# A change to a kernel

A Trainium2 kernel in raw Bass. Each change is traced through the code before it is run; then its result is given, and at the end why.

## The inputs

The reference program's inputs, by name, type and shape:

~~~text
x: float32 [64, 128, 128]
adj: float32 [64, 128, 128]
L0_gnn_w_se: float32 [3, 128]
L0_gnn_b_se: float32 [3]
L0_gnn_conv1_w: float32 [128, 128, 1]
L0_gnn_bn1_g: float32 [128]
L0_gnn_bn1_b: float32 [128]
L0_gnn_bn1_m: float32 [128]
L0_gnn_bn1_v: float32 [128]
L0_gnn_conv2_w: float32 [128, 128, 17]
L0_gnn_bn2_g: float32 [128]
L0_gnn_bn2_b: float32 [128]
L0_gnn_bn2_m: float32 [128]
L0_gnn_bn2_v: float32 [128]
L0_gnn_w_msg: float32 [128, 128]
L0_gnn_b_msg: float32 [128]
L0_gnn_w_ih: float32 [384, 256]
L0_gnn_b_ih: float32 [384]
L0_gnn_w_hh: float32 [384, 128]
L0_gnn_b_hh: float32 [384]
L1_gnn_weight: float32 [128, 128]
L1_gnn_bias: float32 [128]
~~~

## The kernel

This version passes the check below. Parts that the changes do not touch are left out, as marked.

~~~python
import concourse.bass as bass
from concourse import mybir
from contextlib import ExitStack
F32 = mybir.dt.float32
F32R = mybir.dt.float32r
ALU = mybir.AluOpType
ACT = mybir.ActivationFunctionType
AX = mybir.AxisListType
B, N, D = 64, 128, 128
GG = 4
W = GG * N
NG = B // GG
CG = 2 * GG
NS = NG // 2
TAPS = 17
PH = 4
QN = N // PH
QP = QN + 4
EPS = 1e-5
S = 3
MS = D + S
MP = MS + 1
SR = 4 * (S + 1)
XRING, ARING = 8, 6
V_G1, V_B1, V_M1, V_V1, V_G2, V_B2, V_M2, V_V2, V_IR, V_IZ, V_IN, V_HR, V_HZ, V_HN = range(14)
V_MASK = 14
NV = V_MASK + GG
A0, A1, A2, A3, T16, M22, M12, M32, M21, M23 = 0, 4, 8, 12, 16, 17, 21, 25, 29, 33
NW = 37
X12, X21, X32, X23, X11, X31, X13, X33, X22 = range(9)
def gnn_kernel(nc, x_in, adj_in, vec_in, early_in, conv_in, gate_in, late_in, bias_in, out):
    ctx = ExitStack()
    with ctx:
        def sb(name, shape, dt=F32):
            return ctx.enter_context(nc.sbuf_tensor(name, shape, dt))
        def pb(name, width=512):
            return ctx.enter_context(nc.psum_tensor(name, [128, width], F32))
        def sem(name):
            return ctx.enter_context(nc.semaphore(name))
# ... lines 40 to 47 left out
        conv = work[:, 0:NW * D]
        conv_hi = sb("conv_hi", [128, NW * D], F32R)
        conv_lo = sb("conv_lo", [128, NW * D], F32R)
        gate = x_ring[:].rearrange("p s w -> p (s w)")[:, 5 * W:5 * W + 9 * D]
        gate_hi = sb("gate_hi", [128, 9 * D], F32R)
        gate_lo = sb("gate_lo", [128, 9 * D], F32R)
# ... lines 54 to 56 left out
        late = sb("late", [128, 2 * D])
# ... lines 58 to 90 left out
        xc_hi = sb("xc_hi", [128, PH, CG, QN], F32R)
        xc_lo = sb("xc_lo", [128, PH, CG, QN], F32R)
        sq = sb("sq", [128, GG, S])
        sv = sb("sv", [128, GG, S + 1])
        svx = sb("svx", [128, GG, 2, S + 1], F32R)
        pair = sb("pair", [128, 2, GG, 2, 2, S + 1])
        left = sb("left", [128, N], F32R)
        right = sb("right", [128, GG, N], F32R)
        att = [sb(f"att{i}", [128, W])[:] for i in range(2)]
        msg = [sb(f"msg{i}", [128, W])[:] for i in range(2)]
        def piece(i):
            return work[:, i * W:(i + 1) * W]
# ... lines 103 to 106 left out
        h2 = [piece(8), piece(9)]
# ... lines 108 to 112 left out
        pF, pH, pP, pQ = pb("pF"), pb("pH"), pb("pP"), pb("pQ")
# ... lines 114 to 116 left out
        ms = pNR[:].rearrange("p (g v) -> p g v", g=GG)
# ... lines 118 to 120 left out
        vec_loaded, early_loaded, conv_loaded, gate_loaded, late_loaded, bias_loaded = map(
            sem, ("vec_loaded", "early_loaded", "conv_loaded", "gate_loaded", "late_loaded", "bias_loaded"))
# ... lines 123 to 125 left out
            sem, ("ident_zero", "ident_set", "pads_set", "ones_set", "rows_zero"))
        early_rounded, early_split, gate_rounded, gate_split, bias_rounded, bias_split = map(
            sem, ("early_rounded", "early_split", "gate_rounded", "gate_split", "bias_rounded", "bias_split"))
        wsum_set, w_rounded, w_split = map(sem, ("wsum_set", "w_rounded", "w_split"))
        st1_set, mv1_set, ve1_set, rs1_set, nb1_set, hn_set = map(
            sem, ("st1_set", "mv1_set", "ve1_set", "rs1_set", "nb1_set", "hn_set"))
        hT_placed, hhi_set, hT_set, hlo_set = map(sem, ("hT_placed", "hhi_set", "hT_set", "hlo_set"))
        conv1_done, c1_set, pre_set, cxhi_set, cxlo_set = map(
            sem, ("conv1_done", "c1_set", "pre_set", "cxhi_set", "cxlo_set"))
        ms_done, s_set, sq_set, sv_set, svhi_set, svlo_set, pair_set, turned, left_set, right_set = map(
            sem, ("ms_done", "s_set", "sq_set", "sv_set", "svhi_set", "svlo_set", "pair_set", "turned",
                  "left_set", "right_set"))
        dist_done, exp_set, att_set, msg_set, nmp_done, nhi_set, nlo_set = map(
            sem, ("dist_done", "exp_set", "att_set", "msg_set", "nmp_done", "nhi_set", "nlo_set"))
        f_done = [sem(f"f{i}_done") for i in range(1, 6)]
        s1_set, s32_set, t_set, sumE_set, sumO_set, sum_half = map(
            sem, ("s1_set", "s32_set", "t_set", "sumE_set", "sumO_set", "sum_half"))
# ... lines 143 to 149 left out
        def have(eng, s, n):
            if n > 0:
                eng.wait_ge(s, n)
# ... lines 153 to 158 left out
        def half(pair_of, g):
            return pair_of[(g // 2) % 2][:, (g % 2) * W:(g % 2 + 1) * W]
        def graph(t, j):
            return t[:, j * N:(j + 1) * N]
        def turn_bank(g):
            return pI if g == 1 else pF
        def conv1_bank(g):
            return pQ if g == 1 else pH
        def rows_bank(g):
            return (pZ, pI)[g] if g < 2 else pF
        def dist_bank(g):
            return rows_bank(g) if g < 2 else (pH if g % 2 else pF)
        def z_bank(g):
            return pQ if g % 2 else pZ
        def taps(n, first=0):
            return slice(first * D, (first + n) * D)
        W_PARTS = (taps(5, T16), taps(8, M12), taps(8, M21), taps(8, A0), taps(8, A2))
        W_SUMS = (2, 2, 3, 0, 0)
        CX_PARTS = ((X22, X22 + 1), (X12, X21 + 1), (X32, X23 + 1), (X11, X31 + 1), (X13, X33 + 1))
        CX_PRES = (0, 1, 2, 4, 5)
        CX_FILLS = (0, 1, 2, 4, 4)
# ... lines 180 to 183 left out
        def _(sp):
            def load_x(g):
                sp.dma_start(xs(g), x_in[:, g * W:(g + 1) * W]).then_inc(x_loaded[g % XRING], 16)
            def load_adj(g):
                sp.dma_start(adjs(g), adj_in[:, g * W:(g + 1) * W]).then_inc(adj_loaded[g % ARING], 16)
            load_x(0)
            sp.dma_start(early[:], early_in).then_inc(early_loaded, 16)
            load_x(1)
            sp.dma_start(conv[:, 0:TAPS * D], conv_in).then_inc(conv_loaded, 16)
            sp.dma_start(bias_raw, bias_in).then_inc(bias_loaded, 16)
            load_x(2)
            load_x(3)
            load_adj(0)
            load_adj(1)
            sp.dma_start(gate, gate_in).then_inc(gate_loaded, 16)
            load_adj(2)
            load_adj(3)
            load_x(4)
            for g in range(4, ARING):
                load_adj(g)
            sp.wait_ge(gate_split, 1)
            for g in range(5, XRING):
                load_x(g)
# ... lines 207 to 218 left out
        def _(pe):
# ... lines 220 to 223 left out
            def product(acc, side, x, weights):
                for j, w in enumerate(weights):
                    last = split_product(acc[:, side * CG * QN:(side + 1) * CG * QN],
                                         conv_hi[:, w * D:(w + 1) * D], conv_lo[:, w * D:(w + 1) * D],
                                         cx_hi[:, x, :, j:j + QN], cx_lo[:, x, :, j:j + QN],
                                         start=j == 0, stop=j == len(weights) - 1)
                return last
            def four(first, more=False):
                return list(range(first, first + 4)) + ([T16] if more else [])
# ... lines 233 to 235 left out
            def keep_clock(n):
                for _ in range(n):
                    pe.matmul(pP[:, 0:N], ident[:], ident[:], start=True, stop=True)
            def x_turn(g):
                have(pe, hn_set, g + 1)
                if g % 2 == 0:
                    have(pe, nlo_set, g if g > 2 else 0)
                    have(pe, hlo_set, 1 if g == 2 else 0)
                elif g > 1:
                    have(pe, hlo_set, g)
                for j in range(GG):
                    last = pe.transpose(graph(turn_bank(g), j), graph(hn[g % 2], j), ident[:])
                last.then_inc(hT_placed, 1)
            def conv1(g):
                if g == 0:
                    pe.wait_ge(early_split, 1)
                have(pe, hlo_set, g + 1)
                if g % 2 == 0:
                    have(pe, x1_set, g - 3)
                if g > 1:
                    have(pe, c1_set, g)
                split_product(conv1_bank(g)[:], early_hi[:], early_lo[:], half(h_hi, g), half(h_lo, g), True, True)\
                    .then_inc(conv1_done, 1)
# ... lines 259 to 273 left out
            def rows_turn(g):
                have(pe, pair_set, g + 1)
                if g % 2 == 0 and g > 1:
                    have(pe, hlo_set, g + 2)
                elif g > 1:
                    have(pe, exp_set, g)
                pe.transpose(rows_bank(g)[:, 0:N], pair[:].rearrange("p s g x y v -> p (s g x y v)"), ident[:])\
                  .then_inc(turned, 1)
            def distances(g):
                have(pe, left_set, g + 1)
                have(pe, right_set, g + 1)
                if g % 2 and g > 1:
                    have(pe, c1_set, g + 1)
                pe.matmul(dist_bank(g)[:], left[:], right[:].rearrange("r g n -> r (g n)"),
                          start=True, stop=True).then_inc(dist_done, 1)
            def neighbour_sums(g):
# ... lines 290 to 294 left out
                elif g > 1:
                    have(pe, nlo_set, g)
                for j in range(GG):
                    last = pe.matmul(graph(rows_bank(g), j), graph(msg[g % 2], j), graph(att[g % 2], j), start=True, stop=True)
                last.then_inc(nmp_done, 1)
            def gates_h(g):
                if g == 0:
                    pe.wait_ge(gate_split, 1)
                if g % 2 == 0:
                    have(pe, msg_set, min(g + 4, NG))
# ... lines 305 to 314 left out
            def gates_n(g):
                have(pe, nlo_set, g + 1)
                gate_part(pR, 1, 0, half(n_hi, g), half(n_lo, g), False, False)
                gate_part(z_bank(g)[:], 1, 1, half(n_hi, g), half(n_lo, g), False, False)
                if g % 2:
                    have(pe, v_set, g)
                else:
                    have(pe, out_set, g)
                gate_part(pI[:], 1, 2, half(n_hi, g), half(n_lo, g), True, False)
            def gates_c(g):
                have(pe, xclo_set, g + 2 - g % 2)
                j = slice(g % 2 * GG, (g % 2 + 1) * GG)
                m_hi = xc_hi[:, :, j].rearrange("p k g m -> p g k m")
                m_lo = xc_lo[:, :, j].rearrange("p k g m -> p g k m")
                gate_part(pR, 0, 0, m_hi, m_lo, False, True).then_inc(r_done, 1)
                gate_part(pI[:], 0, 2, m_hi, m_lo, False, True).then_inc(i_done, 1)
                gate_part(z_bank(g)[:], 0, 1, m_hi, m_lo, False, True).then_inc(z_done, 1)
# ... lines 332 to 355 left out
                last.then_inc(l1_done, 1)
            def opening():
                pe.wait_ge(ident_set, 1)
                keep_clock(17)
                x_turn(0)
                x_turn(1)
                keep_clock(9)
                conv1(0)
                conv1(1)
                messages(0)
                pe.wait_ge(w_split, 1)
                pe.wait_ge(cxlo_set, 1)
                product(pP, 0, X22, four(M22, True))
                messages(1)
                rows_turn(0)
                pe.wait_ge(w_split, 2)
                pe.wait_ge(cxlo_set, 2)
                product(pP, 1, X12, four(M12, True)).then_inc(f_done[0], 1)
                distances(0)
                rows_turn(1)
                pe.wait_ge(w_split, 3)
                product(pQ, 0, X21, four(M21, True))
                x_turn(2)
                distances(1)
                neighbour_sums(0)
                pe.wait_ge(cxlo_set, 3)
                product(pQ, 1, X23, four(M23)).then_inc(f_done[1], 1)
                conv1(2)
                messages(2)
                x_turn(3)
                neighbour_sums(1)
                pe.wait_ge(s1_set, 1)
                product(pP, 0, X32, four(M32)).then_inc(f_done[2], 1)
                conv1(3)
                messages(3)
                pe.wait_ge(w_split, 5)
                pe.wait_ge(cxlo_set, 5)
                pe.wait_ge(t_set, 1)
                product(pQ, 0, X11, four(A0, True))
                rows_turn(2)
                product(pQ, 1, X13, four(A2)).then_inc(f_done[3], 1)
                distances(2)
                pe.wait_ge(s32_set, 1)
                rows_turn(3)
                product(pP, 0, X31, four(A1))
                distances(3)
                neighbour_sums(2)
                product(pP, 1, X33, four(A3)).then_inc(f_done[4], 1)
                neighbour_sums(3)
                for g in range(2):
                    gates_h(g)
                    gates_n(g)
                    gates_c(g)
            def step(t):
                a, b, p, q, pp, qq = 2 * t + 2, 2 * t + 3, 2 * t, 2 * t + 1, 2 * t - 2, 2 * t - 1
                front, middle = t + 1 < NS, t < NS
# ... lines 412 to 470 left out
        def _(act):
            def split_hi(t, k):
                have(act, c1_set if k == 0 else pre_set, 2 * t + 2 if k == 0 else 5 * t + CX_PRES[k])
                have(act, f_done[CX_FILLS[k]], t)
                act.activation(cx_hi[:, CX_PARTS[k][0]:CX_PARTS[k][1]], cx_source(k), ACT.Copy).then_inc(cxhi_set, 1)
            def round_w(k):
                have(act, wsum_set, W_SUMS[k])
                act.activation(conv_hi[:, W_PARTS[k]], conv[:, W_PARTS[k]], ACT.Copy).then_inc(w_rounded, 1)
            def first(g):
                have(act, nb1_set, g // 2)
                have(act, hT_placed, g - 1)
                for j in range(GG):
                    i = (g % 2) * GG + j
                    last = act.activation(graph(hn[g % 2], j), xs(g, j), ACT.Identity, bias=nb1[:, i:i + 1],
                                          scale=rs1[:, i:i + 1])
                last.then_inc(hn_set, 1)
            def hidden(g):
                have(act, hT_placed, g + 1)
                act.activation(half(h_hi, g), turn_bank(g)[:], ACT.Relu).then_inc(hhi_set, 1)
                have(act, zh_set, g - 3)
                act.activation(half(hT, g), turn_bank(g)[:], ACT.Relu).then_inc(hT_set, 1)
            def conv1_out(g):
                if g == 0:
                    act.wait_ge(pads_set, 1)
                    act.wait_ge(vecs_set, 1)
# ... lines 496 to 502 left out
                               bias=bn_b[:, 0:1], scale=bn_a[:, 0:1]).then_inc(c1_set, 1)
            def messages(g):
                have(act, s_set, g + 1)
                have(act, nmp_done, g - 1)
                act.activation(msg[g % 2].rearrange("p (g d) -> p g d", g=GG), ms[:, :, 0:D], ACT.Relu)\
                   .then_inc(msg_set, 1)
            def left_rows(g):
                have(act, turned, g + 1)
                have(act, dist_done, g)
                if g == 0:
                    act.wait_ge(rows_zero, 2)
                act.activation(left[0:GG * SR, :], rows_bank(g)[0:GG * SR, 0:N], ACT.Copy).then_inc(left_set, 1)
            def decay(g):
                have(act, dist_done, g + 1)
                have(act, nmp_done, g - 1)
                act.activation(att[g % 2], dist_bank(g)[:], ACT.Exp, scale=-1.0).then_inc(exp_set, 1)
            def sums_hi(g):
                have(act, nmp_done, g + 1)
                act.activation(half(n_hi, g), rows_bank(g)[:], ACT.Copy).then_inc(nhi_set, 1)
# ... lines 522 to 530 left out
            def conv_round(t, e):
                have(act, ct_set, 2 * t + e + 1)
                act.activation(xc_hi[:, 2 * e:2 * e + 2], base[e][:], ACT.Relu).then_inc(xchi_set, 1)
            def hidden_gate(g):
                have(act, hidden_done, g + 1)
                have(act, oT_set, g - 1)
                act.activation(cand[g % 2], pN, ACT.Identity, bias=hn_b[:, 0:1], scale=0.5).then_inc(ghn_set, 1)
            def reset_gate(g):
                have(act, r_done, g + 1)
                have(act, rh_set, g)
                act.activation(tr, pR, ACT.Tanh, bias=rz_b[:, 0:1], scale=0.5).then_inc(tr_set, 1)
            def update_gate(g):
                have(act, z_done, g + 1)
                have(act, zn_set, g)
                act.activation(tz, z_bank(g)[:], ACT.Tanh, bias=rz_b[:, 1:2], scale=0.5).then_inc(tz_set, 1)
            def candidate(g):
                have(act, v_set, g + 1)
                act.activation(cand[g % 2], cand[g % 2], ACT.Tanh, bias=vec[:, V_IN:V_IN + 1], scale=1.0)\
                   .then_inc(nn_set, 1)
            def scaled_first(t):
                have(act, f_done[0], t + 1)
                have(act, sumE_set, t)
                act.activation(s22[:], pP[:, 0:CG * QN], ACT.Identity, bias=bn_half[:, 0:1], scale=bn_a[:, 1:2])
                act.activation(s12[:], pP[:, CG * QN:2 * CG * QN], ACT.Identity, bias=bn_half[:, 0:1],
                               scale=bn_a[:, 1:2]).then_inc(s1_set, 1)
            def scaled_third(t):
                have(act, f_done[2], t + 1)
                have(act, sumO_set, t)
                act.activation(s32[:], pP[:, 0:CG * QN], ACT.Identity, bias=bn_half[:, 0:1],
                               scale=bn_a[:, 1:2]).then_inc(s32_set, 1)
            def gates(t):
# ... lines 562 to 568 left out
                reset_gate(p)
                candidate(p)
                update_gate(p)
                if t == 0:
                    first(4)
                    first(5)
                hidden_gate(q)
                reset_gate(q)
                update_gate(q)
            def opening():
                act.dma_start(vec[:], vec_in).then_inc(vec_loaded, 16)
                act.dma_start(late[:], late_in).then_inc(late_loaded, 16)
                act.wait_ge(half_set, 1)
                act.activation(warm[:], neg_half[:, 0:1], ACT.Tanh)
                act.wait_ge(early_loaded, 16)
                act.activation(early_hi[:], early[:, 0:D], ACT.Copy).then_inc(early_rounded, 1)
                hidden(0)
                hidden(1)
                act.wait_ge(bias_loaded, 16)
                act.activation(bias_r[:], bias_raw, ACT.Copy).then_inc(bias_rounded, 1)
                conv1_out(0)
                round_w(0)
                conv1_out(1)
                split_hi(0, 0)
                messages(0)
                round_w(1)
                split_hi(0, 1)
                left_rows(0)
                messages(1)
                round_w(2)
                decay(0)
                split_hi(0, 2)
                left_rows(1)
                first(2)
                first(3)
                scaled_first(0)
                round_w(3)
                hidden(2)
                decay(1)
                round_w(4)
                sums_hi(0)
                conv1_out(2)
                hidden(3)
                split_hi(0, 3)
                split_hi(0, 4)
                messages(2)
                sums_hi(1)
                act.wait_ge(gate_loaded, 16)
                act.activation(gate_hi[:], gate, ACT.Copy).then_inc(gate_rounded, 1)
                scaled_third(0)
                conv1_out(3)
                messages(3)
                left_rows(2)
                decay(2)
                left_rows(3)
                split_hi(1, 0)
                split_hi(1, 1)
                decay(3)
                sums_hi(2)
                split_hi(1, 2)
                sums_hi(3)
                gates(0)
            def step(t):
                a, b, pp, qq = 2 * t + 2, 2 * t + 3, 2 * t - 2, 2 * t - 1
                front, middle = t + 1 < NS, t < NS
# ... lines 634 to 692 left out
        def _(dve):
# ... lines 694 to 708 left out
            def shift1(groups):
                n = (groups[-1] + 1) if groups[0] < 2 else groups[-1] // 2 + 2
                lane = slice(groups[0] % 2 * GG, (groups[-1] % 2 + 1) * GG)
                dve.wait_ge(rs1_set, n)
                dve.scalar_tensor_tensor(nb1[:, lane], mv1[:, lane, 0], -1.0, rs1[:, lane], ALU.mult, ALU.mult)\
                   .then_inc(nb1_set, 1)
            def apply1(g):
                dve.wait_ge(rs1_set, g + 1)
                for j in range(GG):
                    i = g * GG + j
                    last = dve.tensor_scalar(graph(hn[g], j), xs(g, j), mv1[:, i, 0:1], rs1[:, i:i + 1],
                                             ALU.subtract, ALU.mult)
                last.then_inc(hn_set, 1)
            def hidden_lo(g):
                have(dve, hT_set, g + 1)
                have(dve, hidden_done, g - 3)
                dve.scalar_tensor_tensor(half(h_lo, g), turn_bank(g)[:], 0.0, half(h_hi, g).bitcast(F32), ALU.max, ALU.subtract)\
                   .then_inc(hlo_set, 1)
            def pairs(g):
                halves = svx[:].bitcast(F32)
                rows = pair[:].rearrange("p s g x y v -> p s (g x) y v")
                of_x = halves.rearrange("p g x v -> p (g x) v")
                have(dve, ms_done, g + 1)
                dve.tensor_copy(sv[:, :, 0:S], ms[:, :, D:MS]).then_inc(s_set, 1)
                dve.wait_ge(s_set, g + 1)
                dve.tensor_tensor(sq[:], sv[:, :, 0:S], sv[:, :, 0:S], ALU.mult).then_inc(sq_set, 1)
                dve.wait_ge(sq_set, g + 1)
                dve.tensor_reduce(sv[:, :, S], sq[:], AX.X, ALU.add).then_inc(sv_set, 1)
                dve.wait_ge(sv_set, g + 1)
                dve.tensor_copy(svx[:, :, 0, :], sv[:]).then_inc(svhi_set, 1)
                dve.wait_ge(svhi_set, g + 1)
                dve.tensor_tensor(svx[:, :, 1, :], sv[:], halves[:, :, 0, :], ALU.subtract).then_inc(svlo_set, 1)
                dve.wait_ge(svlo_set, g + 1)
                have(dve, turned, g)
                if g == 0:
# ... lines 744 to 749 left out
            def right_rows(g):
                have(dve, turned, g + 1)
                have(dve, dist_done, g)
                if g == 0:
                    dve.wait_ge(rows_zero, 3)
                dve.tensor_tensor(right[0:GG * SR], rows_bank(g)[GG * SR:2 * GG * SR, 0:N].unsqueeze(1)
                                  .to_broadcast([GG * SR, GG, N]),
                                  vec[GG * SR:2 * GG * SR, V_MASK:V_MASK + GG].unsqueeze(2)
                                  .to_broadcast([GG * SR, GG, N]), ALU.mult).then_inc(right_set, 1)
            def masked(g):
                dve.wait_ge(adj_loaded[g % ARING], 16 * (g // ARING + 1))
                have(dve, exp_set, g + 1)
                dve.tensor_tensor(att[g % 2], att[g % 2], adjs(g), ALU.mult).then_inc(att_set, 1)
            def sums_lo(g):
                have(dve, nhi_set, g + 1)
                dve.tensor_tensor(half(n_lo, g), rows_bank(g)[:], half(n_hi, g).bitcast(F32), ALU.subtract).then_inc(nlo_set, 1)
            def split_lo(t, k):
                have(dve, cxhi_set, 5 * t + k + 1)
                part = slice(*CX_PARTS[k])
                dve.tensor_tensor(cx_lo[:, part], cx_source(k), cx_hi[:, part].bitcast(F32), ALU.subtract)\
                   .then_inc(cxlo_set, 1)
            def split_w(k):
                have(dve, w_rounded, k + 1)
                dve.tensor_tensor(conv_lo[:, W_PARTS[k]], conv[:, W_PARTS[k]], conv_hi[:, W_PARTS[k]].bitcast(F32),
                                  ALU.subtract).then_inc(w_split, 1)
# ... lines 775 to 784 left out
            def blend_end(g):
                have(dve, nn_set, g + 1)
                dve.scalar_tensor_tensor(cand[g % 2], tz, 1.0, cand[g % 2], ALU.subtract, ALU.mult).then_inc(zn_set, 1)
                have(dve, zn_set, g + 1)
                dve.tensor_tensor(zh[g % 2], zh[g % 2], cand[g % 2], ALU.subtract).then_inc(oT_set, 1)
# ... lines 790 to 813 left out
            def conv_out(t, e):
                have(dve, f_done[3 + e], t + 1)
                have(dve, (sumE_set, sumO_set)[e], t + 1)
                dve.scalar_tensor_tensor(base[e][:], (pQ, pP)[e][:].rearrange("p (s g m) -> p s g m", s=2, g=CG),
                                         bn_a[:, 1:2], base[e][:], ALU.mult, ALU.add).then_inc(ct_set, 1)
            def conv_lo_out(t, e):
                have(dve, xchi_set, 2 * t + e + 1)
                dve.scalar_tensor_tensor(xc_lo[:, 2 * e:2 * e + 2], base[e][:], 0.0,
                                         xc_hi[:, 2 * e:2 * e + 2].bitcast(F32), ALU.max, ALU.subtract)\
                   .then_inc(xclo_set, 1)
            def between(t):
                have(dve, f_done[1], t + 1)
                have(dve, s1_set, t + 1)
                have(dve, xclo_set, 2 * t)
                dve.scalar_tensor_tensor(base[1][:].rearrange("p s g m -> p s (g m)"),
                                         pQ[:].rearrange("p (s w) -> p s w", s=2), bn_a[:, 1:2],
                                         s22[:].unsqueeze(1).to_broadcast([128, 2, CG * QN]), ALU.mult, ALU.add)\
                   .then_inc(t_set, 1)
            def gates(t):
                p = 2 * t
                conv_out(t, 0)
                conv_lo_out(t, 0)
                conv_out(t, 1)
                conv_lo_out(t, 1)
                if t == 0:
                    sums_lo(3)
                if t == 0:
                    normalise1([4, 5])
                if t + 1 < NS:
                    split_lo(t + 1, 3)
                    split_lo(t + 1, 4)
                blend_start(p)
                if t == 0:
                    shift1([4, 5])
                blend_end(p)
                if t + 3 < NS:
                    normalise1([p + 6, p + 7])
            def opening():
                normalise1([0])
                normalise1([1])
                dve.wait_ge(early_rounded, 1)
                dve.tensor_tensor(early_lo[:], early[:, 0:D], early_hi[:].bitcast(F32), ALU.subtract)\
                   .then_inc(early_split, 1)
                apply1(0)
                apply1(1)
                hidden_lo(0)
                hidden_lo(1)
                dve.wait_ge(bias_rounded, 1)
                dve.tensor_tensor(bias_r[32:64, :], bias_raw[32:64], bias_r[32:64, :].bitcast(F32), ALU.subtract)\
                   .then_inc(bias_split, 1)
                split_w(0)
                split_lo(0, 0)
                pairs(0)
                normalise1([2, 3])
                split_w(1)
                split_lo(0, 1)
                pairs(1)
                right_rows(0)
                split_w(2)
                split_lo(0, 2)
                shift1([2, 3])
                masked(0)
                right_rows(1)
                split_w(3)
                hidden_lo(2)
                masked(1)
                sums_lo(0)
                split_w(4)
                between(0)
                hidden_lo(3)
                pairs(2)
                split_lo(0, 3)
                split_lo(0, 4)
                sums_lo(1)
                dve.wait_ge(gate_rounded, 1)
                dve.tensor_tensor(gate_lo[:], gate, gate_hi[:].bitcast(F32), ALU.subtract).then_inc(gate_split, 1)
                pairs(3)
                right_rows(2)
                masked(2)
                right_rows(3)
                split_lo(1, 0)
                split_lo(1, 1)
                masked(3)
                sums_lo(2)
                split_lo(1, 2)
                gates(0)
            def step(t):
                a, b, pp, qq = 2 * t + 2, 2 * t + 3, 2 * t - 2, 2 * t - 1
                front, middle = t + 1 < NS, t < NS
# ... lines 903 to 942 left out
        def _(pool):
# ... lines 944 to 954 left out
            def scale1(groups):
                n = (groups[-1] + 1) if groups[0] < 2 else groups[-1] // 2 + 2
                lane = slice(groups[0] % 2 * GG, (groups[-1] % 2 + 1) * GG)
                pool.wait_ge(ve1_set, n)
                have(pool, hn_set, groups[0] if groups[0] > 1 else 0)
                pool.tensor_tensor(rs1[:, lane], ve1[:, lane], neg_half[:, lane], ALU.pow).then_inc(rs1_set, 1)
# ... lines 961 to 964 left out
            def pairs_of(c):
                return vec[:, c:c + V_G2 - V_G1 + 1:V_G2 - V_G1]
# ... lines 967 to 970 left out
            pool.tensor_scalar(bn_v[:], pairs_of(V_V1), EPS, None, ALU.add).then_inc(bnv_set, 1)
            pool.tensor_tensor(rz_s[:], vec[:, V_IR:V_IZ + 1], vec[:, V_HR:V_HZ + 1], ALU.add).then_inc(rzs_set, 1)
            pool.tensor_scalar(hn_b[:], vec[:, V_HN:V_HN + 1], 0.5, None, ALU.mult)
            pool.wait_ge(bnv_set, 1)
            pool.tensor_tensor(bn_rs[:], bn_v[:], neg_half[:, 0:2], ALU.pow).then_inc(bnrs_set, 1)
            pool.wait_ge(rzs_set, 1)
            pool.tensor_scalar(rz_b[:], rz_s[:], 0.5, None, ALU.mult)
            pool.wait_ge(bnrs_set, 1)
            pool.tensor_tensor(bn_a[:], bn_rs[:], pairs_of(V_G1), ALU.mult).then_inc(bna_set, 1)
            pool.wait_ge(bna_set, 1)
            pool.tensor_tensor(bn_t[:], bn_a[:], pairs_of(V_M1), ALU.mult).then_inc(bnt_set, 1)
            pool.wait_ge(bnt_set, 1)
            pool.tensor_tensor(bn_b[:], pairs_of(V_B1), bn_t[:], ALU.subtract).then_inc(bnb_set, 1)
            pool.wait_ge(bnb_set, 1)
            pool.tensor_scalar(bn_half[:], bn_b[:, 1:2], 0.5, None, ALU.mult).then_inc(vecs_set, 1)
            scale1([0])
            scale1([1])
            pool.wait_ge(hn_set, 2)
            pool.wait_ge(conv_loaded, 16)
            pool.tensor_tensor(conv[:, taps(8, M12)], conv[:, taps(8, A0)], conv[:, taps(8, A2)], ALU.add)\
                .then_inc(wsum_set, 1)
            pool.wait_ge(wsum_set, 1)
            pool.tensor_tensor(conv[:, taps(4, M22)], conv[:, taps(4, M12)], conv[:, taps(4, M32)], ALU.add)\
                .then_inc(wsum_set, 1)
            two = conv[:, taps(16, A0)].rearrange("p (a b w) -> p a b w", a=2, b=2)
            pool.tensor_tensor(conv[:, taps(8, M21)].rearrange("p (a w) -> p a w", a=2), two[:, :, 0], two[:, :, 1],
                               ALU.add).then_inc(wsum_set, 1)
            def with_bias(g):
                have(pool, h2_set, g + 1)
                if g == 0:
                    pool.wait_ge(late_loaded, 16)
                pool.tensor_tensor(x1[g % 2].rearrange("p (g d) -> p g d", g=GG), x1[g % 2].rearrange("p (g d) -> p g d", g=GG),
                                   l1_bias, ALU.add).then_inc(x1b_set, 1)
# ... lines 1004 to 1020 left out
                                   s32[:].unsqueeze(1).to_broadcast([128, 2, CG * QN]), ALU.add)\
                    .then_inc(sumO_set, 1)
            def opening():
                pre(pool, 0, 1)
                pre(pool, 0, 2)
                scale1([2, 3])
                pre(pool, 0, 3)
                pre(pool, 0, 4)
                pre(pool, 0, 5)
                sums(0)
                pool.wait_ge(pair_set, 4)
                for k in range(1, 6):
                    pre(pool, 1, k)
                scale1([4, 5])
            def step(t):
                pp, qq = 2 * t - 2, 2 * t - 1
                front, middle = t + 1 < NS, t < NS
                if t + 2 < NS:
# ... lines 1039 to 1058 left out
def kernel(**inputs):
# ... lines 1060 to 1069 left out
    bias[0] = bias[32] = np.tile(row, 2)
# ... lines 1071 to 1086 left out
    args = [nc.dram_tensor(k, a.shape, F32, kind="ExternalInput").ap() for k, a in arrays.items()]
    out = nc.dram_tensor("out", (N, B * D), F32, kind="ExternalOutput").ap()
# ... lines 1089 to 1093 left out
~~~

## The check

Each version is built for the chip and then run in the instruction-level simulator with its race detector on. The run must end, and the outputs must be finite and agree with the reference within bounds. A version can fail by a data race, a semaphore race, a deadlock, NaN or inf, wrong values, a read of memory that it has not written, or a refusal by the build. The simulator fills memory that was never written with NaN and refuses most reads of bytes that still belong to an earlier tile.

## Change 1, to the kernel above

~~~diff
--- before.py
+++ after.py
@@ -91,7 +91,7 @@
         xc_hi = sb("xc_hi", [128, PH, CG, QN], F32R)
         xc_lo = sb("xc_lo", [128, PH, CG, QN], F32R)
         sq = sb("sq", [128, GG, S])
-        sv = sb("sv", [128, GG, S + 1])
+        sv = [sb(f"sv{i}", [128, GG, S + 1]) for i in range(2)]
         svx = sb("svx", [128, GG, 2, S + 1], F32R)
         pair = sb("pair", [128, 2, GG, 2, 2, S + 1])
         left = sb("left", [128, N], F32R)
@@ -126,7 +126,7 @@
             sem, ("ident_zero", "ident_set", "pads_set", "ones_set", "rows_zero"))
         early_rounded, early_split, gate_rounded, gate_split, bias_rounded, bias_split = map(
             sem, ("early_rounded", "early_split", "gate_rounded", "gate_split", "bias_rounded", "bias_split"))
-        wsum_set, w_rounded, w_split = map(sem, ("wsum_set", "w_rounded", "w_split"))
+        wsum_set, wodd_set, w_rounded, w_split = map(sem, ("wsum_set", "wodd_set", "w_rounded", "w_split"))
         st1_set, mv1_set, ve1_set, rs1_set, nb1_set, hn_set = map(
             sem, ("st1_set", "mv1_set", "ve1_set", "rs1_set", "nb1_set", "hn_set"))
         hT_placed, hhi_set, hT_set, hlo_set = map(sem, ("hT_placed", "hhi_set", "hT_set", "hlo_set"))
@@ -160,6 +160,8 @@
             return pair_of[(g // 2) % 2][:, (g % 2) * W:(g % 2 + 1) * W]
         def graph(t, j):
             return t[:, j * N:(j + 1) * N]
+        def msg_of(g):
+            return (h2 if 1 < g < 4 else msg)[g % 2]
         def turn_bank(g):
             return pI if g == 1 else pF
         def conv1_bank(g):
@@ -173,7 +175,7 @@
         def taps(n, first=0):
             return slice(first * D, (first + n) * D)
         W_PARTS = (taps(5, T16), taps(8, M12), taps(8, M21), taps(8, A0), taps(8, A2))
-        W_SUMS = (2, 2, 3, 0, 0)
+        W_SUMS = (2, 1, 0, 0, 0)
         CX_PARTS = ((X22, X22 + 1), (X12, X21 + 1), (X32, X23 + 1), (X11, X31 + 1), (X13, X33 + 1))
         CX_PRES = (0, 1, 2, 4, 5)
         CX_FILLS = (0, 1, 2, 4, 4)
@@ -187,8 +189,8 @@
             def load_adj(g):
                 sp.dma_start(adjs(g), adj_in[:, g * W:(g + 1) * W]).then_inc(adj_loaded[g % ARING], 16)
             load_x(0)
+            load_x(1)
             sp.dma_start(early[:], early_in).then_inc(early_loaded, 16)
-            load_x(1)
             sp.dma_start(conv[:, 0:TAPS * D], conv_in).then_inc(conv_loaded, 16)
             sp.dma_start(bias_raw, bias_in).then_inc(bias_loaded, 16)
             load_x(2)
@@ -199,6 +201,7 @@
             load_adj(2)
             load_adj(3)
             load_x(4)
+            sp.dma_start(late[:], late_in).then_inc(late_loaded, 16)
             for g in range(4, ARING):
                 load_adj(g)
             sp.wait_ge(gate_split, 1)
@@ -295,7 +298,7 @@
                 elif g > 1:
                     have(pe, nlo_set, g)
                 for j in range(GG):
-                    last = pe.matmul(graph(rows_bank(g), j), graph(msg[g % 2], j), graph(att[g % 2], j), start=True, stop=True)
+                    last = pe.matmul(graph(rows_bank(g), j), graph(msg_of(g), j), graph(att[g % 2], j), start=True, stop=True)
                 last.then_inc(nmp_done, 1)
             def gates_h(g):
                 if g == 0:
@@ -356,56 +359,61 @@
                 last.then_inc(l1_done, 1)
             def opening():
                 pe.wait_ge(ident_set, 1)
-                keep_clock(17)
+                keep_clock(15)
                 x_turn(0)
+                keep_clock(3)
                 x_turn(1)
-                keep_clock(9)
                 conv1(0)
                 conv1(1)
                 messages(0)
+                keep_clock(5)
                 pe.wait_ge(w_split, 1)
                 pe.wait_ge(cxlo_set, 1)
                 product(pP, 0, X22, four(M22, True))
                 messages(1)
-                rows_turn(0)
                 pe.wait_ge(w_split, 2)
                 pe.wait_ge(cxlo_set, 2)
                 product(pP, 1, X12, four(M12, True)).then_inc(f_done[0], 1)
-                distances(0)
-                rows_turn(1)
                 pe.wait_ge(w_split, 3)
                 product(pQ, 0, X21, four(M21, True))
-                x_turn(2)
-                distances(1)
-                neighbour_sums(0)
                 pe.wait_ge(cxlo_set, 3)
                 product(pQ, 1, X23, four(M23)).then_inc(f_done[1], 1)
+                pe.wait_ge(s1_set, 1)
+                product(pP, 0, X32, four(M32)).then_inc(f_done[2], 1)
+                pe.wait_ge(w_split, 4)
+                pe.wait_ge(cxlo_set, 4)
+                pe.wait_ge(t_set, 1)
+                product(pQ, 0, X11, four(A0, True))
+                x_turn(2)
+                pe.wait_ge(w_split, 5)
+                pe.wait_ge(cxlo_set, 5)
+                product(pQ, 1, X13, four(A2)).then_inc(f_done[3], 1)
+                rows_turn(0)
                 conv1(2)
+                pe.wait_ge(s32_set, 1)
+                product(pP, 0, X31, four(A1))
                 messages(2)
                 x_turn(3)
+                product(pP, 1, X33, four(A3)).then_inc(f_done[4], 1)
+                rows_turn(1)
+                conv1(3)
+                distances(0)
+                distances(1)
+                messages(3)
+                neighbour_sums(0)
                 neighbour_sums(1)
-                pe.wait_ge(s1_set, 1)
-                product(pP, 0, X32, four(M32)).then_inc(f_done[2], 1)
-                conv1(3)
-                messages(3)
-                pe.wait_ge(w_split, 5)
-                pe.wait_ge(cxlo_set, 5)
-                pe.wait_ge(t_set, 1)
-                product(pQ, 0, X11, four(A0, True))
+                gates_h(0)
+                gates_n(0)
+                gates_c(0)
                 rows_turn(2)
-                product(pQ, 1, X13, four(A2)).then_inc(f_done[3], 1)
+                gates_h(1)
                 distances(2)
-                pe.wait_ge(s32_set, 1)
                 rows_turn(3)
-                product(pP, 0, X31, four(A1))
+                gates_n(1)
                 distances(3)
                 neighbour_sums(2)
-                product(pP, 1, X33, four(A3)).then_inc(f_done[4], 1)
+                gates_c(1)
                 neighbour_sums(3)
-                for g in range(2):
-                    gates_h(g)
-                    gates_n(g)
-                    gates_c(g)
             def step(t):
                 a, b, p, q, pp, qq = 2 * t + 2, 2 * t + 3, 2 * t, 2 * t + 1, 2 * t - 2, 2 * t - 1
                 front, middle = t + 1 < NS, t < NS
@@ -475,6 +483,7 @@
                 act.activation(cx_hi[:, CX_PARTS[k][0]:CX_PARTS[k][1]], cx_source(k), ACT.Copy).then_inc(cxhi_set, 1)
             def round_w(k):
                 have(act, wsum_set, W_SUMS[k])
+                have(act, wodd_set, 1 if k == 2 else 0)
                 act.activation(conv_hi[:, W_PARTS[k]], conv[:, W_PARTS[k]], ACT.Copy).then_inc(w_rounded, 1)
             def first(g):
                 have(act, nb1_set, g // 2)
@@ -484,11 +493,15 @@
                     last = act.activation(graph(hn[g % 2], j), xs(g, j), ACT.Identity, bias=nb1[:, i:i + 1],
                                           scale=rs1[:, i:i + 1])
                 last.then_inc(hn_set, 1)
-            def hidden(g):
+            def hidden_hi(g):
                 have(act, hT_placed, g + 1)
                 act.activation(half(h_hi, g), turn_bank(g)[:], ACT.Relu).then_inc(hhi_set, 1)
+            def hidden_full(g):
                 have(act, zh_set, g - 3)
                 act.activation(half(hT, g), turn_bank(g)[:], ACT.Relu).then_inc(hT_set, 1)
+            def hidden(g):
+                hidden_hi(g)
+                hidden_full(g)
             def conv1_out(g):
                 if g == 0:
                     act.wait_ge(pads_set, 1)
@@ -503,8 +516,11 @@
                                bias=bn_b[:, 0:1], scale=bn_a[:, 0:1]).then_inc(c1_set, 1)
             def messages(g):
                 have(act, s_set, g + 1)
-                have(act, nmp_done, g - 1)
-                act.activation(msg[g % 2].rearrange("p (g d) -> p g d", g=GG), ms[:, :, 0:D], ACT.Relu)\
+                if 1 < g < 4:
+                    act.wait_ge(w_split, 5)
+                else:
+                    have(act, nmp_done, g - 1)
+                act.activation(msg_of(g).rearrange("p (g d) -> p g d", g=GG), ms[:, :, 0:D], ACT.Relu)\
                    .then_inc(msg_set, 1)
             def left_rows(g):
                 have(act, turned, g + 1)
@@ -569,65 +585,75 @@
                 reset_gate(p)
                 candidate(p)
                 update_gate(p)
-                if t == 0:
-                    first(4)
-                    first(5)
                 hidden_gate(q)
                 reset_gate(q)
                 update_gate(q)
             def opening():
                 act.dma_start(vec[:], vec_in).then_inc(vec_loaded, 16)
-                act.dma_start(late[:], late_in).then_inc(late_loaded, 16)
                 act.wait_ge(half_set, 1)
                 act.activation(warm[:], neg_half[:, 0:1], ACT.Tanh)
                 act.wait_ge(early_loaded, 16)
                 act.activation(early_hi[:], early[:, 0:D], ACT.Copy).then_inc(early_rounded, 1)
-                hidden(0)
-                hidden(1)
+                hidden_hi(0)
+                hidden_full(0)
+                hidden_hi(1)
                 act.wait_ge(bias_loaded, 16)
                 act.activation(bias_r[:], bias_raw, ACT.Copy).then_inc(bias_rounded, 1)
                 conv1_out(0)
-                round_w(0)
+                hidden_full(1)
                 conv1_out(1)
                 split_hi(0, 0)
+                round_w(0)
+                round_w(1)
                 messages(0)
-                round_w(1)
                 split_hi(0, 1)
+                round_w(2)
+                split_hi(0, 2)
+                messages(1)
+                round_w(3)
+                split_hi(0, 3)
+                scaled_first(0)
+                round_w(4)
+                split_hi(0, 4)
+                act.wait_ge(gate_loaded, 16)
+                act.activation(gate_hi[:], gate, ACT.Copy).then_inc(gate_rounded, 1)
+                first(2)
+                scaled_third(0)
+                hidden(2)
+                first(3)
                 left_rows(0)
-                messages(1)
-                round_w(2)
-                decay(0)
-                split_hi(0, 2)
-                left_rows(1)
-                first(2)
-                first(3)
-                scaled_first(0)
-                round_w(3)
-                hidden(2)
-                decay(1)
-                round_w(4)
-                sums_hi(0)
                 conv1_out(2)
                 hidden(3)
-                split_hi(0, 3)
-                split_hi(0, 4)
+                left_rows(1)
                 messages(2)
+                conv1_out(3)
+                decay(0)
+                decay(1)
+                messages(3)
+                conv_round(0, 0)
+                sums_hi(0)
+                conv_round(0, 1)
                 sums_hi(1)
-                act.wait_ge(gate_loaded, 16)
-                act.activation(gate_hi[:], gate, ACT.Copy).then_inc(gate_rounded, 1)
-                scaled_third(0)
-                conv1_out(3)
-                messages(3)
+                split_hi(1, 0)
+                hidden_gate(0)
                 left_rows(2)
+                reset_gate(0)
                 decay(2)
+                update_gate(0)
                 left_rows(3)
-                split_hi(1, 0)
+                candidate(0)
+                decay(3)
                 split_hi(1, 1)
-                decay(3)
+                split_hi(1, 2)
                 sums_hi(2)
-                split_hi(1, 2)
+                first(4)
+                split_hi(1, 3)
+                hidden_gate(1)
+                first(5)
+                reset_gate(1)
                 sums_hi(3)
-                gates(0)
+                update_gate(1)
+                split_hi(1, 4)
             def step(t):
                 a, b, pp, qq = 2 * t + 2, 2 * t + 3, 2 * t - 2, 2 * t - 1
                 front, middle = t + 1 < NS, t < NS
@@ -724,20 +750,24 @@
                 have(dve, hidden_done, g - 3)
                 dve.scalar_tensor_tensor(half(h_lo, g), turn_bank(g)[:], 0.0, half(h_hi, g).bitcast(F32), ALU.max, ALU.subtract)\
                    .then_inc(hlo_set, 1)
+            def coordinates(g):
+                have(dve, ms_done, g + 1)
+                dve.tensor_copy(sv[g % 2][:, :, 0:S], ms[:, :, D:MS]).then_inc(s_set, 1)
             def pairs(g):
+                coordinates(g)
+                pair_rows(g)
+            def pair_rows(g):
                 halves = svx[:].bitcast(F32)
                 rows = pair[:].rearrange("p s g x y v -> p s (g x) y v")
                 of_x = halves.rearrange("p g x v -> p (g x) v")
-                have(dve, ms_done, g + 1)
-                dve.tensor_copy(sv[:, :, 0:S], ms[:, :, D:MS]).then_inc(s_set, 1)
                 dve.wait_ge(s_set, g + 1)
-                dve.tensor_tensor(sq[:], sv[:, :, 0:S], sv[:, :, 0:S], ALU.mult).then_inc(sq_set, 1)
+                dve.tensor_tensor(sq[:], sv[g % 2][:, :, 0:S], sv[g % 2][:, :, 0:S], ALU.mult).then_inc(sq_set, 1)
                 dve.wait_ge(sq_set, g + 1)
-                dve.tensor_reduce(sv[:, :, S], sq[:], AX.X, ALU.add).then_inc(sv_set, 1)
+                dve.tensor_reduce(sv[g % 2][:, :, S], sq[:], AX.X, ALU.add).then_inc(sv_set, 1)
                 dve.wait_ge(sv_set, g + 1)
-                dve.tensor_copy(svx[:, :, 0, :], sv[:]).then_inc(svhi_set, 1)
+                dve.tensor_copy(svx[:, :, 0, :], sv[g % 2][:]).then_inc(svhi_set, 1)
                 dve.wait_ge(svhi_set, g + 1)
-                dve.tensor_tensor(svx[:, :, 1, :], sv[:], halves[:, :, 0, :], ALU.subtract).then_inc(svlo_set, 1)
+                dve.tensor_tensor(svx[:, :, 1, :], sv[g % 2][:], halves[:, :, 0, :], ALU.subtract).then_inc(svlo_set, 1)
                 dve.wait_ge(svlo_set, g + 1)
                 have(dve, turned, g)
                 if g == 0:
@@ -835,68 +865,79 @@
                 conv_lo_out(t, 0)
                 conv_out(t, 1)
                 conv_lo_out(t, 1)
-                if t == 0:
-                    sums_lo(3)
-                if t == 0:
-                    normalise1([4, 5])
                 if t + 1 < NS:
                     split_lo(t + 1, 3)
                     split_lo(t + 1, 4)
                 blend_start(p)
-                if t == 0:
-                    shift1([4, 5])
                 blend_end(p)
                 if t + 3 < NS:
                     normalise1([p + 6, p + 7])
             def opening():
                 normalise1([0])
                 normalise1([1])
+                apply1(0)
                 dve.wait_ge(early_rounded, 1)
                 dve.tensor_tensor(early_lo[:], early[:, 0:D], early_hi[:].bitcast(F32), ALU.subtract)\
                    .then_inc(early_split, 1)
-                apply1(0)
                 apply1(1)
                 hidden_lo(0)
                 hidden_lo(1)
+                dve.wait_ge(conv_loaded, 16)
+                odd = conv[:, taps(16, A0)].rearrange("p (a b w) -> p a b w", a=2, b=2)
+                dve.tensor_tensor(conv[:, taps(8, M21)].rearrange("p (a w) -> p a w", a=2), odd[:, :, 0], odd[:, :, 1],
+                                  ALU.add).then_inc(wodd_set, 1)
                 dve.wait_ge(bias_rounded, 1)
                 dve.tensor_tensor(bias_r[32:64, :], bias_raw[32:64], bias_r[32:64, :].bitcast(F32), ALU.subtract)\
                    .then_inc(bias_split, 1)
+                split_lo(0, 0)
                 split_w(0)
-                split_lo(0, 0)
-                pairs(0)
-                normalise1([2, 3])
+                coordinates(0)
                 split_w(1)
                 split_lo(0, 1)
-                pairs(1)
+                split_w(2)
+                coordinates(1)
+                split_lo(0, 2)
+                normalise1([2, 3])
+                split_w(3)
+                split_lo(0, 3)
+                between(0)
+                shift1([2, 3])
+                split_w(4)
+                split_lo(0, 4)
+                pair_rows(0)
+                hidden_lo(2)
+                pair_rows(1)
+                hidden_lo(3)
                 right_rows(0)
-                split_w(2)
-                split_lo(0, 2)
-                shift1([2, 3])
+                coordinates(2)
+                right_rows(1)
                 masked(0)
-                right_rows(1)
-                split_w(3)
-                hidden_lo(2)
                 masked(1)
+                coordinates(3)
+                conv_out(0, 0)
                 sums_lo(0)
-                split_w(4)
-                between(0)
-                hidden_lo(3)
-                pairs(2)
-                split_lo(0, 3)
-                split_lo(0, 4)
+                conv_lo_out(0, 0)
+                conv_out(0, 1)
                 sums_lo(1)
-                dve.wait_ge(gate_rounded, 1)
-                dve.tensor_tensor(gate_lo[:], gate, gate_hi[:].bitcast(F32), ALU.subtract).then_inc(gate_split, 1)
-                pairs(3)
+                conv_lo_out(0, 1)
+                pair_rows(2)
+                pair_rows(3)
                 right_rows(2)
+                normalise1([4, 5])
+                blend_start(0)
                 masked(2)
                 right_rows(3)
+                shift1([4, 5])
                 split_lo(1, 0)
                 split_lo(1, 1)
                 masked(3)
+                blend_end(0)
                 sums_lo(2)
                 split_lo(1, 2)
-                gates(0)
+                split_lo(1, 3)
+                sums_lo(3)
+                split_lo(1, 4)
+                normalise1([6, 7])
             def step(t):
                 a, b, pp, qq = 2 * t + 2, 2 * t + 3, 2 * t - 2, 2 * t - 1
                 front, middle = t + 1 < NS, t < NS
@@ -973,28 +1014,24 @@
             pool.tensor_scalar(hn_b[:], vec[:, V_HN:V_HN + 1], 0.5, None, ALU.mult)
             pool.wait_ge(bnv_set, 1)
             pool.tensor_tensor(bn_rs[:], bn_v[:], neg_half[:, 0:2], ALU.pow).then_inc(bnrs_set, 1)
+            scale1([0])
             pool.wait_ge(rzs_set, 1)
             pool.tensor_scalar(rz_b[:], rz_s[:], 0.5, None, ALU.mult)
             pool.wait_ge(bnrs_set, 1)
             pool.tensor_tensor(bn_a[:], bn_rs[:], pairs_of(V_G1), ALU.mult).then_inc(bna_set, 1)
             pool.wait_ge(bna_set, 1)
             pool.tensor_tensor(bn_t[:], bn_a[:], pairs_of(V_M1), ALU.mult).then_inc(bnt_set, 1)
+            scale1([1])
             pool.wait_ge(bnt_set, 1)
             pool.tensor_tensor(bn_b[:], pairs_of(V_B1), bn_t[:], ALU.subtract).then_inc(bnb_set, 1)
             pool.wait_ge(bnb_set, 1)
             pool.tensor_scalar(bn_half[:], bn_b[:, 1:2], 0.5, None, ALU.mult).then_inc(vecs_set, 1)
-            scale1([0])
-            scale1([1])
-            pool.wait_ge(hn_set, 2)
             pool.wait_ge(conv_loaded, 16)
             pool.tensor_tensor(conv[:, taps(8, M12)], conv[:, taps(8, A0)], conv[:, taps(8, A2)], ALU.add)\
                 .then_inc(wsum_set, 1)
             pool.wait_ge(wsum_set, 1)
             pool.tensor_tensor(conv[:, taps(4, M22)], conv[:, taps(4, M12)], conv[:, taps(4, M32)], ALU.add)\
                 .then_inc(wsum_set, 1)
-            two = conv[:, taps(16, A0)].rearrange("p (a b w) -> p a b w", a=2, b=2)
-            pool.tensor_tensor(conv[:, taps(8, M21)].rearrange("p (a w) -> p a w", a=2), two[:, :, 0], two[:, :, 1],
-                               ALU.add).then_inc(wsum_set, 1)
             def with_bias(g):
                 have(pool, h2_set, g + 1)
                 if g == 0:
@@ -1021,17 +1058,18 @@
                                    s32[:].unsqueeze(1).to_broadcast([128, 2, CG * QN]), ALU.add)\
                     .then_inc(sumO_set, 1)
             def opening():
-                pre(pool, 0, 1)
-                pre(pool, 0, 2)
+                for k in range(1, 6):
+                    pre(pool, 0, k)
                 scale1([2, 3])
-                pre(pool, 0, 3)
-                pre(pool, 0, 4)
-                pre(pool, 0, 5)
                 sums(0)
-                pool.wait_ge(pair_set, 4)
-                for k in range(1, 6):
-                    pre(pool, 1, k)
+                pool.wait_ge(gate_rounded, 1)
+                pool.tensor_tensor(gate_lo[:], gate, gate_hi[:].bitcast(F32), ALU.subtract).then_inc(gate_split, 1)
+                pre(pool, 1, 1)
+                pre(pool, 1, 2)
+                pre(pool, 1, 3)
                 scale1([4, 5])
+                pre(pool, 1, 4)
+                pre(pool, 1, 5)
             def step(t):
                 pp, qq = 2 * t - 2, 2 * t - 1
                 front, middle = t + 1 < NS, t < NS
~~~

### Trace

1. The diff in order, with no judgement.
- `sv` becomes two buffers; `wodd_set` is new; `msg_of` sends groups 2 and 3 to `h2` (pieces 8 and 9 of `work`); `W_SUMS` is (2,1,0,0,0).
- SP: `load_x(1)` precedes early; the `late` load moves from ACT to SP.
- PE: `neighbour_sums` reads `msg_of(g)`; `opening` is reordered, with all convolution products early and `gates_h/n/c(0)` before `rows_turn(2)`.
- ACT: `round_w(2)` waits on `wodd_set`; `hidden` is split; `messages` waits on `w_split` 5 for groups 2 and 3; `opening` is reordered.
- DVE: `coordinates`/`pair_rows` replace `pairs`; the odd weight sum arrives; `gate_lo` leaves; `opening` is reordered.
- Pool: `scale1` moves; `hn_set` 2 and `pair_set` 4 waits go; `gate_lo` arrives.

2. `sv`. `coordinates(2)` rewrites `sv[0]`. Have the reads of group 0 ended? `pair_rows(0)` passes `dve.wait_ge(svlo_set, g + 1)` on the same queue beforehand, and that increment belongs to the last reader of `sv[0]`. `coordinates(3)` follows `pair_rows(1)` likewise. `s_set` still counts 1 to 4 from one engine. This closes.

3. `msg_of`. Piece 8 is columns 4096..4607 and piece 9 is 4608..5119. `conv` ends at 37*128 = 4736, so the pieces cover taps 32..36 of the M21 part. The readers are `round_w(2)` and `split_w(2)`; `act.wait_ge(w_split, 5)` is past both. The matmul reads the same `msg_of(g)`. `messages(4)` returns to `msg[0]`, with `nmp_done` 3 covering its old reader.

4. Weight sums. Part 0 (taps 16..20) needs the second pool sum: count 2. Part 1 (21..28) needs the first: count 1. Part 2 (29..36) needs `wodd_set` 1. Parts 3 and 4 are raw loads; ACT has passed `wsum_set` 2, which follows `conv_loaded` on Pool. Every count matches.

5. Removed waits on Pool. `pair_set` 4 used to follow `split_lo(0, 4)` on DVE. Can `pre(pool, 1, k)` overwrite a source still being read? The body of `pre` is left out. Any use of groups 2 and 3 needs `conv1_out(2)`, hence `conv1(2)`, which PE issues after `wait_ge(cxlo_set, 5)`. That data path closes it. `gate_lo` on Pool reads SBUF only, after `gate_rounded`, and still gives `gate_split`, which SP awaits before refilling slots 5 to 7.

6. Deadlock walk of the early part. `conv1_out(0)` needs `conv1_done` 1, from `hlo_set` 1 and `hT_set` 1; `hidden_full(0)` precedes it. `conv1(1)` needs `hT_set` 2, given after `conv1_out(0)`. `messages(0)` on ACT needs `s_set` 1, from `coordinates(0)` after `split_w(0)`, and `round_w(0)` is already issued. `between(0)` needs `f_done[1]` and `s1_set`; these need `w_split` 3 and `cxlo_set` 3, both earlier on DVE. `t_set` then frees X11. `x_turn(2)` needs `hn_set` 3 from `first(2)`, whose `nb1_set` follows `between(0)`. No cycle.

7. Middle part. `rows_turn(0)` needs `pair_set` 1, after `split_lo(0, 4)`; `left_rows(0)` follows. `hidden(3)` needs `x_turn(3)`, which needs `hn_set` 4 and `hlo_set` 3, both available. `messages(3)` on ACT needs `s_set` 4 after `masked(1)`, and both decays precede it on ACT. `conv_round(0, 0)` needs `ct_set` 1 from `conv_out(0, 0)`, after `coordinates(3)`. The order runs through.

8. Moved gates on PE. The old order put `gates_h(0)` and `gates_n(0)` after `neighbour_sums(3)`, whose branch `elif g > 1: have(pe, nlo_set, g)` gave `nlo_set` 3, if its hidden condition is the even/odd split. The new order is `neighbour_sums(0)`, `neighbour_sums(1)`, `gates_h(0)`, `gates_n(0)`, `gates_c(0)`. Which banks do they write? `rows_bank(1)` is `pI`, so `neighbour_sums(1)` leaves its sums in `pI`. Its readers are `sums_hi(1)` on ACT and `sums_lo(1)` on DVE, which completes `nlo_set` 2.

`gates_n(0)` runs `have(pe, nlo_set, g + 1)`, which is 1, then the even branch `have(pe, out_set, g)`, which is 0 and so emits nothing, then `gate_part(pI[:], 1, 2, ..., True, False)`. That is a starting write over `pI` with only `nlo_set` 1 behind it.

9. Does another printed wait carry `nlo_set` 2? `gates_h(0)` prints `gate_split` 1 and `msg_set` min(4, NG) = 4. ACT gives `msg_set` 4 in `messages(3)`, before `conv_round(0, 0)`, `sums_hi(0)`, `conv_round(0, 1)` and `sums_hi(1)`. `gate_split` comes from Pool after `sums(0)`, which is no order on DVE's `sums_lo(1)`. `gates_c(0)` waits for `xclo_set` 2, which follows `sums_lo(1)` on DVE, but it stands after `gates_n(0)`.

On DVE, `sums_lo(0)` raises `nlo_set` to 1, then `conv_lo_out(0, 0)`, `conv_out(0, 1)` and only then `sums_lo(1)`. So PE is released while `sums_hi(1)` still has `conv_round(0, 1)` in front of it. The `pR` and `pZ` parts only delay PE; no semaphore orders the `pI` write against the two reads.

10. The same question for `pZ`. `gates_n` continues `z_bank(0)` = `pZ` with start False, so the group opens earlier, in `gates_h(0)`, before the printed `nlo_set` 1 wait. `sums_hi(0)` and `sums_lo(0)` read `pZ`. Lines 305 to 314 are left out, so a wait there is possible and this one stays open. Such a hidden wait would have to reach `nlo_set` 2 to protect `pI` as well. The Trainium skill's PSUM page states that the hardware does not arbitrate TensorE writes against ScalarE or VectorE reads of one bank and quadrant; they collide.

11. Remaining places. `gates_n(1)` needs `v_set` 1 from `blend_start(0)`, after `right_rows(2)`; `rows_turn(2)` precedes it on PE. `rows_turn(3)` has `exp_set` 3 for `pF`, and `neighbour_sums(2)` follows `distances(3)`, so the rows in `pF` have been read. `gates_h(1)` follows `gates_c(0)`, so `conv_out(0, 0)` has left `pQ`.

12. Weighing. No cycle, unwritten read or count mismatch appears. The met fault is the `pI` write of `gates_n(0)` against `sums_hi(1)` and `sums_lo(1)`, unordered by any printed line. Wrong neighbour sums would follow from it, but the detector should report the access first. The reservation is the unseen body of `gates_h`. The forecast is a data race on PSUM.

Verdict before the run: it fails with a data race (chance of passing: 17 in 100).

### Result

The version passed the check. It also gave the right result on a Trainium2 chip.

## Why change 1 passed

A near version deadlocked:

~~~text
DeadlockException: Deadlock detected!
simulate(): machine quiescent with 30 timeline(s) still parked — deadlock:
  core 0 I-2607: parked on SemWait { wait: SyncWait { sync_type: semaphore, id: 180, ant_name: Some("nmp_done"), wait_mode: sem_ge_imm, wait_value: Some(1), wait_reg: None }, receive_overhead_ns: 8 }
  core 0 I-3535: parked on SemWait { wait: SyncWait { sync_type: semaphore, id: 177, ant_name: Some("exp_set"), wait_mode: sem_ge_imm, wait_value: Some(1), wait_reg: None }, receive_overhead_ns: 7 }
[cut]
~~~

From that version to this one:

~~~diff
--- before.py
+++ after.py
@@ -161,4 +161,6 @@
         def graph(t, j):
             return t[:, j * N:(j + 1) * N]
+        def msg_of(g):
+            return (h2 if 1 < g < 4 else msg)[g % 2]
         def turn_bank(g):
             return pI if g == 1 else pF
@@ -297,5 +299,5 @@
                     have(pe, nlo_set, g)
                 for j in range(GG):
-                    last = pe.matmul(graph(rows_bank(g), j), graph(msg[g % 2], j), graph(att[g % 2], j), start=True, stop=True)
+                    last = pe.matmul(graph(rows_bank(g), j), graph(msg_of(g), j), graph(att[g % 2], j), start=True, stop=True)
                 last.then_inc(nmp_done, 1)
             def gates_h(g):
@@ -515,6 +517,9 @@
             def messages(g):
                 have(act, s_set, g + 1)
-                have(act, nmp_done, g - 1)
-                act.activation(msg[g % 2].rearrange("p (g d) -> p g d", g=GG), ms[:, :, 0:D], ACT.Relu)\
+                if 1 < g < 4:
+                    act.wait_ge(w_split, 5)
+                else:
+                    have(act, nmp_done, g - 1)
+                act.activation(msg_of(g).rearrange("p (g d) -> p g d", g=GG), ms[:, :, 0:D], ACT.Relu)\
                    .then_inc(msg_set, 1)
             def left_rows(g):
~~~

The easiest place to break was ACT's `messages(2)`, issued before `decay(0)`. The near version ran `have(act, nmp_done, g - 1)` there, which for g = 2 is `nmp_done` 1. Its message has I-2607 parked on `nmp_done` 1, likely that wait, and I-3535 on `exp_set` 1, likely `masked(0)` on DVE.

The cycle is in the code. `neighbour_sums(0)` raises `nmp_done` to 1 and multiplies by `att[0]`, which `masked(0)` finishes. `masked(0)` needs `exp_set` 1 from `decay(0)`. ACT's queue holds `decay(0)` behind `messages(2)`.

The wait was there because group 2 reused `msg[0]`. `msg_of(g)` sends groups 2 and 3 to `h2`, and `act.wait_ge(w_split, 5)` replaces the wait. That count comes from `split_w(4)`, which DVE issues before `pair_rows(0)`, so nothing in the cycle feeds it. It also covers the aliasing: `h2` starts at column 4096, inside the M21 taps (3712 to 4735), whose raw readers `round_w(2)` and `split_w(2)` are finished by then.

In the kernel before the change, `decay(0)` and `sums_hi(0)` stood ahead of `messages(2)`, so the same wait was harmless. The rule is in the code: an ACT wait cannot depend on later work in ACT's own stream. The chip run was separately right.

The trace in hindsight. Steps 8, 9 and 12 went wrong. Step 8 ended "with only `nlo_set` 1 behind it", which leaves out whatever the unprinted lines of `gates_h(0)` wait for. Step 9 ended "no semaphore orders the `pI` write against the two reads". That is firmer than its evidence: it shows only that no printed wait does so. Step 10 kept the `pZ` access open, yet step 12 ranked the `pI` one as the met fault. The run reported no race there; which line orders the pair is not shown by the printed code or the result.

Step 7 checked `messages(3)` with "both decays precede it on ACT" and never visited `messages(2)`, which stands before `decay(0)`. Applying the old wait, `nmp_done` 1, to that printed position would have shown why `msg_of` exists. Step 3 tested the new buffer for aliasing of the weights and for its matmul reader, but did not follow the removed wait or the later writers of `h2`.

To carry over. When a reorder moves a consumer ahead of same-engine work that feeds its old buffer-reuse wait, trace that wait back to its producer. Then check that the replacement buffer's wait depends on nothing later in that engine's stream.
